# A change to a kernel

A Trainium2 kernel in raw Bass. Each change is traced through the code before it is run; then its result is given, and at the end why.

## The inputs

From the reference program:

~~~python
kernel_name = 'mk_decoder_postln_d1_seqx_r4_29e252'
~~~

The reference program's inputs, by name, type and shape:

~~~text
x: float32 [16, 256, 512]
ctx_2048: float32 [16, 256, 512]
L0_attn_Wq: float32 [512, 512]
L0_attn_bq: float32 [512]
L0_attn_Wk: float32 [512, 512]
L0_attn_bk: float32 [512]
L0_attn_Wv: float32 [512, 512]
L0_attn_bv: float32 [512]
L0_attn_Wo: float32 [512, 512]
L0_attn_bo: float32 [512]
L0_xattn_time_decay: float32 [512]
L0_xattn_time_first: float32 [512]
L0_ffn_W_gate: float32 [16, 512]
L0_ffn_W_qkv: float32 [1536, 512]
~~~

## The kernel

This version passes the check below. Parts that the changes do not touch are left out, as marked.

~~~python
import concourse.bass as bass
from concourse import mybir
from collections import namedtuple
from contextlib import ExitStack
NB, S, D = 16, 256, 512
NH, HD = 16, 32
P = 128
CC = D // P
TT = S // P
NG = 4
HG = NH // NG
VW = 2 * HD
# ... lines 13 to 17 left out
W_Q, W_K, W_V, W_O, W_FQ, W_FK, W_FV = range(7)
NW = 7
PA_JOBS, PA_Q, PA_K, PA_V, PA_WO = 8, 0, 2, 4, 6
PF_JOBS, PF_X2, PF_Q, PF_K, PF_V = 7, 0, 1, 3, 5
A_JOBS, A_M, A_OT = 8, (0, 1, 3, 5), (2, 4, 6, 7)
A_M_FIRST, A_OT_FIRST = (0, 1, 2, 4), (3, 5, 6, 7)
F_JOBS, F_KT, F_M = 5, 0, (1, 2, 3, 4)
F_LINKS, F_LINK_K3, F_LINK_PICKED = 25, 11, 15
A_LINKS, W_LINKS = 5, 1
TILES = 3 * NG
W_JOBS, W_X1J, W_YJ = 4, 0, 2
U_JOBS, U_X2, U_GATE, U_GATE_T = 3, 0, 1, 2
CONSTS = 2
LAST = NB - 1
Rec = namedtuple("Rec", "max e1 e2 d key ev val y")
def build(nc, x_d, xT_d, ctxT_d, weights_d, gate_d, ch_bias_d, row_bias_d, decay_d, first_d, out_d):
    f32, f32r, bf16 = mybir.dt.float32, mybir.dt.float32r, mybir.dt.bfloat16
    ALU, ACT, AX = mybir.AluOpType, mybir.ActivationFunctionType, mybir.AxisListType
    V, A, T, G = nc.vector, nc.scalar, nc.tensor, nc.gpsimd
    ctx = ExitStack()
    with ctx:
# ... lines 39 to 121 left out
        pp = pb("pp")
# ... lines 123 to 126 left out
        pw = pb("pw")
# ... lines 128 to 134 left out
        a_job, a_free, f_job, f_free = sem("a_job"), sem("a_free"), sem("f_job"), sem("f_free")
        pa_job, pa_free, pf_job, pf_free = sem("pa_job"), sem("pa_free"), sem("pf_job"), sem("pf_free")
        pa_hi, pf_hi, ot_hi, x2_hi = sem("pa_hi"), sem("pf_hi"), sem("ot_hi"), sem("x2_hi")
        a_sq, a_max, f_sq, f_max = sem("a_sq"), sem("a_max"), sem("f_sq"), sem("f_max")
        a_mhi, f_mhi = sem("a_mhi"), sem("f_mhi")
        a_sk, a_exp, f_sk, f_exp = sem("a_sk"), sem("a_exp"), sem("f_sk"), sem("f_exp")
        a_pv, a_och, f_pv, f_och = sem("a_pv"), sem("a_och"), sem("f_pv"), sem("f_och")
        a_po, a_norm, f_po, f_norm = sem("a_po"), sem("a_norm"), sem("f_po"), sem("f_norm")
        a_stk = [sem(f"a_stk{g}") for g in range(NG)]
        f_stk = [sem(f"f_stk{g}") for g in range(NG)]
        a_mrow = [sem(f"a_mrow{g}") for g in range(NG)]
        f_mrow = [sem(f"f_mrow{g}") for g in range(NG)]
        w_job, w_free = sem("w_job"), sem("w_free")
        u_job, u_free = sem("u_job"), sem("u_free")
# ... lines 149 to 162 left out
        def first_batch(b):
            return isinstance(b, int) and b == 0
# ... lines 165 to 171 left out
        def x_of(b):
            return x_bufs[b % 3]
        def bank_f(b, job):
            if is_last(b):
                return po if job in (PF_Q + 1, PF_K + 1, PF_V + 1) else pp
            if b == LAST - 1:
                return pw if job == PF_K + 1 else pp
            return pw if job in (PF_K + 1, PF_V + 1) else pp
        def bank_of(b, job):
            if first_batch(b):
# ... lines 182 to 188 stand in the diff
        class Chain:
            def __init__(self, eng, s, per, b):
                self.eng, self.s, self.base, self.per, self.n = eng, s, per * b, per, 0
# ... lines 192 to 194 left out
            def wait(self):
                self.eng.wait_ge(self.s, self.base + self.n)
            def link(self, ins):
                self.mark(ins)
                self.wait()
            def close(self):
                assert self.n == self.per, self.n
        def values_done(b):
            return PA_JOBS * NB if isinstance(b, int) and b == NB else PA_JOBS * b + PA_WO
        block = ctx.enter_context(nc.Block())
        @block.sync
        def _(sp):
            def load_xr_of(b, stk, count):
                for g in range(NG):
                    wait(sp, stk[g], count)
# ... lines 210 to 213 left out
            def stack_max(b, g, job, s_mhi, s_free, mrow):
                wait(sp, s_mhi, NG * b + g + 1)
                for part in range(2):
                    if part:
                        wait(sp, s_free, job + 1)
# ... lines 219 to 221 left out
            def load_ctx(b, c):
                wait(sp, w_den, 2 * (CC * b + c - HC + 1))
                sp.dma_start(w.val[:, c % HC, :], ctxT_d[b, P * c:P * (c + 1)]).then_inc(load_v[c % HC], 16)
            def store(b, x):
                wait(sp, x3_ready, b + 1)
# ... lines 227 to 250 left out
            def max_a(b, g):
                stack_max(b, g, A_JOBS * b + max_job(b, g), a_mhi, a_free, a_mrow)
            def max_f(b, g):
                stack_max(b, g, F_JOBS * b + F_M[g], f_mhi, f_free, f_mrow)
# ... lines 255 to 343 left out
        def _(pe):
# ... lines 345 to 368 left out
            def tokens_out(bank, w, c, hi_t=xt_hi, lo_t=xt_lo, middle=None, at=CC // 2, each=None):
                return products(bank[:, 0:D], tokens(P * c, P, hi_t, lo_t), weight(w, 0, D), middle, at, each)
# ... lines 371 to 404 left out
            def scores_sk(b, g, tiles, mrow, key, s_sk, s_exp, shared):
# ... lines 406 to 408 left out
                for i in tiles:
# ... lines 410 to 428 left out
                    if i < 2:
                        mm = mask(out[:].rearrange("p (h q) -> p h q", h=2)[:, :, 0:P], mask_kq, 2)
                    else:
                        mm = mask(out[:].rearrange("p (h q) -> p h q", h=HG), mask_kq, HG)
                    mm.then_inc(s_sk, 1)
            def values(b, g, value, s_exp, s_norm, s_pv):
                if g:
                    pe.wait_ge(s_norm, NG * b + g)
                pe.wait_ge(s_exp, TILES * b + 3 * (g + 1))
                for pair in range(HG // 2):
                    at = S * pair
# ... lines 440 to 443 left out
                    for j in range(2):
                        k = 2 * pair + j
                        mm = T.matmul(po[VW * j:VW * j + HD + 1, at + P:at + S], value(1, HG * g + k), prob1[:, k, :],
                                      start=False, stop=True, skip_group_check=True)
                mm.then_inc(s_pv, 1)
            def turn(b, g, s_och, s_po):
                pe.wait_ge(s_och, NG * b + g + 1)
                for c in range(TT):
                    for pair in range(HG // 2):
                        at = P * (HG // 2 * c + pair)
                        mm = T.transpose(po[:, at:at + P], o_ch[:, pair, P * c:P * (c + 1)], ident[:])
                mm.then_inc(s_po, 1)
            def out_transpose(b, g):
                pe.wait_ge(a_norm, NG * b + g + 1)
                wait(pe, a_free, A_JOBS * b + out_job(b, g))
                for c in range(TT):
                    mm = T.transpose(pt[:, P * c:P * (c + 1)], o_tok[:, c, :], ident[:])
                mm.then_inc(a_job, 1)
            def turn_half(bank, src, half):
                for i in range(HC):
                    for c in range(TT):
                        ch = P * (HC * half + i)
                        mm = T.transpose(bank[:, S * i + P * c:S * i + P * (c + 1)], src[:, c, ch:ch + P], ident[:])
                return mm
            def x1_transpose(b, half):
                pe.wait_ge(x1_ready, b + 1)
# ... lines 470 to 475 stand in the diff
                if b < LAST - 1:
                    pe.wait_ge(w_free, W_JOBS * (b + 1) + W_X1J + 2)
                elif b == LAST - 1:
                    pe.wait_ge(w_free, W_JOBS * (b + 1) + W_X1J + 1)
                else:
                    pe.wait_ge(w_free, W_JOBS * (b + 1))
                turn_half(pw, x_of(b), 0).then_inc(u_job, 1)
                pe.wait_ge(pa_free, values_done(min(b + 2, NB)))
                wait(pe, pf_free, PF_JOBS * b)
                turn_half(pp, x_of(b), 1).then_inc(pf_job, 1)
            def y_transpose(b, half):
# ... lines 487 to 497 stand in the diff
                        mm = T.transpose(pw[:, at:at + P], w.y[:, i, P * c:P * (c + 1)], ident[:])
                mm.then_inc(w_job, 1)
            def key_a(h, lo, n, rows):
# ... lines 501 to 506 left out
            def project_a(b, job, middle=None):
                each = None
                if first_batch(b):
                    def each(c):
# ... lines 511 to 514 left out
                        if job == PA_WO and c == CC - 1:
                            pe.wait_ge(a_free, A_JOBS * (b + 1))
                        pe.wait_ge(w_split_lo, CC * (W_Q, W_K, W_V, W_O)[job // 2] + c + 1)
                        if job == PA_Q and c == CC - 1:
                            pe.wait_ge(xt_ready, 1)
                    if job == PA_WO:
                        pe.wait_ge(a_free, A_JOBS * b + out_job(b, NG - 2) + 1)
                    elif PA_K <= job < PA_V:
                        pe.wait_ge(pa_free, job - 1)
                    elif job == PA_V + 1:
                        pe.wait_ge(pa_free, PA_K + 2)
                    elif job > PA_WO:
                        pe.wait_ge(pa_free, PA_JOBS * b + job)
                else:
                    if job == PA_Q:
                        pe.wait_ge(xt_ready, b + 1)
# ... lines 531 to 544 stand in the diff
                    mm = tokens_out(bank_of(b, job), W_V, job - PA_V, middle=middle, each=each)
                else:
                    mm = tokens_out((pp, pw)[job - PA_WO], W_O, job - PA_WO, k_hi, k_lo, middle=middle, each=each)
                mm.then_inc(pa_job, 1)
            def project_f(b, job, middle=None):
                if job == PF_Q:
                    pe.wait_ge(u_free, U_JOBS * b + U_X2 + 1)
                weight_split(b, W_FQ if job < PF_K else W_FK if job < PF_V else W_FV)
                bank = bank_f(b, job)
# ... lines 554 to 564 stand in the diff
                    mm = channels_out(bank, W_FQ, job - PF_Q, middle)
# ... lines 566 to 572 stand in the diff
                wait(pe, s_before, before)
                for c in range(TT):
                    mm = T.transpose(pt[0:3 * HD, P * c:P * (c + 1)],
                                     k3[:, c, :, :].rearrange("p a d -> p (a d)").bitcast(f32), ident[:])
# ... lines 577 to 583 stand in the diff
                pe.wait_ge(u_free, U_JOBS * b + U_GATE_T)
                for c in range(TT):
                    mm = T.transpose(pw[:, P * c:P * (c + 1)], logit_t[:, P * c:P * (c + 1)], ident[:])
                mm.then_inc(u_job, 1)
            def sq_a(b, g, *tiles):
                scores_sq(b, g, tiles, a_stk, 96, key_a, a_sq, a_max)
            def sq_f(b, g, *tiles):
                scores_sq(b, g, tiles, f_stk, 48, key_f, f_sq, f_max)
            def sk_a(b, g, *tiles):
                scores_sk(b, g, tiles, a_mrow, key_a, a_sk, a_exp, False)
            def sk_f(b, g, *tiles):
                scores_sk(b, g, tiles, f_mrow, key_f, f_sk, f_exp, True)
            def max_a(b, g, s_before=None, before=0):
                if s_before is None:
                    s_before, before = a_free, A_JOBS * b + max_job(b, g)
                max_transpose(a_max, TILES * b + 3 * (g + 1), s_before, before, a_job)
            def max_f(b, g, s_before=None, before=0):
                if s_before is None:
                    s_before, before = f_free, F_JOBS * b + F_M[g]
                max_transpose(f_max, TILES * b + 3 * (g + 1), s_before, before, f_job)
            def values_a(b, g):
                values(b, g, value_a, a_exp, a_norm, a_pv)
            def values_f(b, g):
                values(b, g, value_f, f_exp, f_norm, f_pv)
            def turn_a(b, g):
                turn(b, g, a_och, a_po)
            def turn_f(b, g):
                turn(b, g, f_och, f_po)
            def iteration(t, last=False):
# ... lines 613 to 748 stand in the diff
                return v_f[:, c, :]
            def opening():
                pe.wait_ge(consts, CONSTS)
                for job in range(PA_WO):
                    project_a(0, job)
                sq_a(0, 0, 0, 1, 2)
                max_a(0, 0)
# ... lines 756 to 758 left out
                for g in range(NG):
# ... lines 760 to 771 left out
                    if g == 0:
                        pe.wait_ge(pa_free, values_done(0))
# ... lines 774 to 781 left out
                pe.wait_ge(a_exp, TILES)
                keep(sk[0], 12)
                x1_transpose(0, 0)
                project_a(1, PA_Q + 1)
                x1_transpose(0, 1)
                project_a(1, PA_K)
                keep(sk[0], 12)
# ... lines 789 to 812 stand in the diff
                x1_transpose(LAST, 1)
                sk_f(b, 3, 2)
                values_f(b, 3)
                b = LAST - 1
                gate_logits(b)
                project_f(b, PF_K)
                gate_transpose(b)
# ... lines 820 to 824 left out
                pe.wait_ge(f_free, F_JOBS * b + F_KT + 1)
                pe.wait_ge(f_max, TILES * b)
# ... lines 827 to 830 left out
                pe.wait_ge(f_exp, TILES * b)
# ... lines 832 to 837 left out
                pe.wait_ge(f_norm, NG * b)
# ... lines 839 to 894 left out
        def _(act):
# ... lines 896 to 910 left out
            def exps_f(b, g, *tiles):
                exps(b, g, tiles, f_sk, f_exp)
# ... lines 913 to 917 left out
            def copy_f(b, g):
                value_copy(b, g, f_pv, f_och)
# ... lines 920 to 926 left out
            def row_hi(job, s_job, s_read, read, s_mhi):
                act.wait_ge(s_job, job + 1)
                wait(act, s_read, read)
                A.activation(max_rows[:, 0, :], pt[0:HG * TT, 0:P], ACT.Copy).then_inc(s_mhi, 1)
            def row_hi_a(b, g, s_read=None, read=0):
                if g:
                    s_read, read = a_mrow[g - 1], 32 * (b + 1)
                row_hi(A_JOBS * b + max_job(b, g), a_job, s_read, read, a_mhi)
            def row_hi_f(b, g, s_read=None, read=0):
                if g:
                    s_read, read = f_mrow[g - 1], 32 * (b + 1)
                row_hi(F_JOBS * b + F_M[g], f_job, s_read, read, f_mhi)
            def carry_exps(b, c):
# ... lines 940 to 942 left out
                else:
                    act.wait_ge(w_free, W_JOBS * b + W_X1J + c // HC + 1)
# ... lines 945 to 951 left out
            def now_exps(b, c):
                d = w.d[:, c % HC, :]
                A.activation(d, d, ACT.Exp, scale=-1.0, bias=now_high[:, 0:1]).then_inc(w_now, 1)
            def x_split_hi(b):
                act.wait_ge(load_xr, 16 * (b + 1))
                wait(act, pf_job, PF_JOBS * (b - 2))
                wait(act, pa_job, PA_JOBS * (b - 1) + PA_WO)
                A.activation(xt_hi[:], x_raw[:], ACT.Copy).then_inc(xt_hi_ready, 1)
            def qk_hi(b, job):
                which, n = (0, job - PA_Q) if job < PA_K else (1, job - PA_K)
                dst = (q_hi, k_hi)[which]
                act.wait_ge(pa_job, PA_JOBS * b + job + 1)
                for i in range(2):
                    c = 2 * n + i
                    e = A.activation(dst[:, c, :], bank_of(b, job)[:, S * i:S * (i + 1)], ACT.Identity,
                                     bias=ch_bias[:, which, c:c + 1])
                e.then_inc(pa_hi, 1)
            def value_out(b, c):
                act.wait_ge(pa_job, PA_JOBS * b + PA_V + c + 1)
                if first_batch(b) and c == 0:
                    act.wait_ge(pa_free, PA_V)
                bank = bank_of(b, PA_V + c)
                A.activation(v_a[:, c, :, 0:HD], bank[:].rearrange("p (h d) -> p h d", h=NH), ACT.Copy)\
                    .then_inc(pa_free, 1)
            def fq_hi(b, n):
                act.wait_ge(pf_job, PF_JOBS * b + PF_Q + n + 1)
                A.activation(q_hi[:, 2 * n:2 * n + 2, :].rearrange("p c t -> p (c t)"), bank_f(b, PF_Q + n)[:], ACT.Copy)\
                    .then_inc(pf_hi, 1)
# ... lines 980 to 985 left out
            def third_norm(b, x):
# ... lines 987 to 991 left out
                        e.then_inc(x3_ready, 1)
                        act.wait_ge(x3_ready, b + c + 1)
                        act.dma_start(out_d[b, P * c:P * (c + 1)], x[:, c, :]).then_inc(stored, 16)
# ... lines 995 to 1074 stand in the diff
                    act.wait_ge(s_job, count)
                    A.activation(xt_hi[:, HC * half:HC * (half + 1), :].rearrange("p c t -> p (c t)"), bank[:],
                                 ACT.Copy).then_inc(x2_hi, 1)
            def load_weight(w):
                act.dma_start(w_raw[:, w, :, :], weights_d[w].rearrange("c p d -> p c d")).then_inc(load_w[w][0], 16)
            def opening():
# ... lines 1081 to 1134 left out
                now_exps(0, 0)
                now_exps(0, 1)
                qk_hi(1, PA_K)
                carry_exps(0, 2)
                now_exps(0, 2)
                qk_hi(1, PA_K + 1)
# ... lines 1141 to 1154 stand in the diff
                fq_hi(LAST - 1, 0)
                exps_f(b, 2, 2)
                now_exps(LAST, 1)
                copy_f(b, 2)
                row_hi_f(b, 3)
                fq_hi(LAST - 1, 1)
# ... lines 1161 to 1220 left out
        def _(dve):
# ... lines 1222 to 1240 left out
            def maxima_a(b, g, *tiles):
                maxima(b, g, tiles or (0, 1, 2), a_sq, a_max)
            def maxima_f(b, g, *tiles):
                maxima(b, g, tiles or (0, 1, 2), f_sq, f_max)
            def rows_a(b, g):
                rows(b, g, a_mhi, a_free)
# ... lines 1247 to 1289 left out
            def divide(b, c):
                dve.wait_ge(w_den, 2 * (CC * b + c) + 1)
                key = w.key[:, c % HC, :]
                V.reciprocal(key, key).then_inc(w_rec, 1)
            def second_residual(b, half, x):
                dve.wait_ge(w_job, W_JOBS * b + W_YJ + half + 1)
                cols = slice(HC * P * half, HC * P * (half + 1))
                V.tensor_tensor(x[:, :, cols], pw[:].rearrange("p (c d) -> p c d", c=TT), x[:, :, cols],
                                ALU.add).then_inc(w_free, 1)
            def second_stats(ch, b, x):
                dve.wait_ge(w_free, W_JOBS * b + W_YJ + 2)
                ln_stats(ch, 1, x)
            def second_norm(b, x):
                ln_apply(1, b, x, x2_ready)
# ... lines 1304 to 1319 left out
            def fq_lo(b, n):
                dve.wait_ge(pf_hi, 2 * b + n + 1)
                V.tensor_tensor(q_lo[:, 2 * n:2 * n + 2, :].rearrange("p c t -> p (c t)"), bank_f(b, PF_Q + n)[:],
                                q_hi[:, 2 * n:2 * n + 2, :].rearrange("p c t -> p (c t)").bitcast(f32),
                                ALU.subtract).then_inc(pf_free, 1)
            def out_lo(b, g):
                dve.wait_ge(ot_hi, NG * b + g + 1)
                V.scalar_tensor_tensor(k_lo[:, g, :], pt[:, 0:S], ch_bias[:, 2, g:g + 1],
                                       k_hi[:, g, :].bitcast(f32), ALU.add, ALU.subtract).then_inc(a_free, 1)
            def normalise_a(ch, b, g):
                if g:
                    dve.wait_ge(a_job, A_JOBS * b + out_job(b, g - 1) + 1)
                normalise(ch, b, g, a_po, a_norm)
            def first_residual(b, c, x):
                if c == 0:
                    dve.wait_ge(xa_ready, b + 1)
                dve.wait_ge(pa_job, PA_JOBS * b + PA_WO + c + 1)
                V.tensor_tensor(x[:, c, :], (pp, pw)[c][:], x[:, c, :], ALU.add).then_inc(pa_free, 1)
# ... lines 1338 to 1340 left out
            def gate_out(b):
                dve.wait_ge(u_job, U_JOBS * b + U_GATE + 1)
                V.tensor_copy(logit_t[0:NH, :], pw[0:NH, 0:S]).then_inc(u_free, 1)
# ... lines 1344 to 1361 left out
            def pick(ch, b, job, c, dst):
                dve.wait_ge(pf_job, PF_JOBS * b + job + c + 1)
                V.tensor_tensor(picked, bank_f(b, job + c)[:].rearrange("p (h d) -> p h d", h=NH),
                                g_ind[:, c, :].unsqueeze(2).to_broadcast([P, NH, HD]), ALU.mult).then_inc(pf_free, 1)
                dve.wait_ge(pf_free, PF_JOBS * b + job + c + 1)
# ... lines 1367 to 1371 left out
            def pick_value(ch, b, c):
                pick(ch, b, PF_V, c, v_sel)
                ch.link(V.tensor_scalar(v_f[:, c, 0:HD], v_sel[:, c, :], g_val[:, c:c + 1], None, ALU.mult))
            def third_residual(ch, b, g, x):
                normalise(ch, b, g, f_po, f_norm)
                dve.wait_ge(f_norm, NG * b + g + 1)
                cols = slice(P * g, P * (g + 1))
                ch.link(V.tensor_tensor(x[:, :, cols], x[:, :, cols], o_tok[:], ALU.add))
            def last_third_residual(b, x):
                ch = Chain(dve, dve_f, F_LINKS, b)
                ch.n = F_LINKS - 3
                third_residual(ch, b, NG - 1, x)
            def third_stats(b, x):
                ch = Chain(dve, dve_f, F_LINKS, b)
                ch.n = F_LINKS - 1
                ln_stats(ch, 2, x)
                ch.close()
            def iteration(t, last=False):
                r, b = t - 1, t - 2
                f = b >= 0
# ... lines 1392 to 1502 stand in the diff
            V.memset(logit_t[:], 0.0).then_inc(dve_once, 1)
            V.memset(w_max[:, :, 0:1], 0.0)
            V.memset(w_e2[:, :, 0:1], 0.0)
# ... lines 1506 to 1511 left out
            def opening():
                cha = Chain(dve, dve_a, A_LINKS, 0)
# ... lines 1514 to 1567 left out
                recurrence_start(0, 2)
                qk_lo(1, PA_K)
                divide(0, 0)
                qk_lo(1, PA_K + 1)
# ... lines 1572 to 1594 stand in the diff
                maxima_f(b, 3, 2)
                rows_f(b, 3)
                divide(LAST, 0)
                third_residual(chf, b, 2, x_of(b))
                fq_lo(r, 1)
                recurrence_start(LAST, 2)
# ... lines 1601 to 1606 left out
                chf = Chain(dve, dve_f, F_LINKS, r)
# ... lines 1608 to 1612 left out
                dve.wait_ge(f_job, F_JOBS * r + F_KT + 1)
                V.tensor_copy(kf_stack[0:3 * HD, :], pt[0:3 * HD, 0:S]).then_inc(f_free, 1)
# ... lines 1615 to 1628 left out
                chy = Chain(dve, dve_w, W_LINKS, LAST)
# ... lines 1630 to 1670 left out
        def _(pool):
# ... lines 1672 to 1749 left out
                products(0, 3)
                split_lo(W_FK)
            def iteration(t, last=False):
# ... lines 1753 to 1764 stand in the diff
                if not last:
# ... lines 1766 to 1780 stand in the diff
                b, r = LAST - 2, LAST - 1
                weighted(LAST, 0)
# ... lines 1783 to 1836 left out
~~~

## The check

Each version is built for the chip and then run in the instruction-level simulator with its race detector on. The run must end, and the outputs must be finite and agree with the reference within bounds. A version can fail by a data race, a semaphore race, a deadlock, NaN or inf, wrong values, a read of memory that it has not written, or a refusal by the build. The simulator fills memory that was never written with NaN and refuses most reads of bytes that still belong to an earlier tile.

## Change 1, to the kernel above

~~~diff
--- before.py
+++ after.py
@@ -182,7 +182,7 @@
                 return (pp, pw, pp, pw, po, pp)[job]
             if isinstance(b, int) and b == 1:
                 return (pp, po, pp, po, pp, pp)[job]
-            return pp
+            return pw if job in (PA_K, PA_V) else pp
         def wait(eng, s, value):
             if not isinstance(value, int) or value > 0:
                 eng.wait_ge(s, value)
@@ -470,6 +470,8 @@
                 wait(pe, w_free, W_JOBS * b + W_X1J + half)
                 if half == 1 and b == LAST:
                     pe.wait_ge(u_free, U_JOBS * (b - 1) + U_X2 + 1)
+                elif half == 1 and b:
+                    pe.wait_ge(pa_free, PA_JOBS * (b + 1) + PA_V + 1)
                 turn_half(pw, x_of(b), half).then_inc(w_job, 1)
             def x2_transpose(b):
                 pe.wait_ge(x2_ready, b + 1)
@@ -487,11 +489,14 @@
                 pe.wait_ge(w_yr, CC * b + HC * (half + 1))
                 pe.wait_ge(w_free, W_JOBS * b + W_YJ + half)
                 if half == 0:
-                    wait(pe, u_free, U_JOBS * b)
+                    if b == LAST:
+                        pe.wait_ge(u_free, U_JOBS * b)
+                    else:
+                        wait(pe, u_free, U_JOBS * (b - 1) + U_X2 + 1)
                     if b == LAST:
                         pe.wait_ge(pf_free, PF_JOBS * (b - 1) + PF_K + 2)
-                else:
-                    wait(pe, pf_free, PF_JOBS * b)
+                elif b:
+                    pe.wait_ge(pf_free, PF_JOBS * (b - 1) + PF_K + 2)
                 for c in range(TT):
                     for i in range(HC):
                         at = HC * P * c + P * i
@@ -531,14 +536,16 @@
                     if job == PA_WO:
                         wait(pe, pf_free, PF_JOBS * (b - 1))
                         pe.wait_ge(a_free, A_JOBS * (b + 1))
-                    if job == PA_WO + 1:
-                        wait(pe, w_free, W_JOBS * b)
                     if isinstance(b, int) and b == 1 and PA_Q < job <= PA_V:
                         pe.wait_ge(pa_free, PA_JOBS * b + job - 1)
+                    elif job < PA_K:
+                        wait(pe, pa_free, PA_JOBS * b + job)
                     elif job < PA_WO:
-                        wait(pe, pa_free, PA_JOBS * b + job)
+                        pe.wait_ge(pa_free, PA_JOBS * b + job - 1)
+                        if job == PA_K:
+                            pe.wait_ge(w_free, W_JOBS * (b - 1) + W_X1J + 1)
                 if job < PA_K:
-                    mm = channels_out(bank_of(b, job), W_Q, job - PA_Q, each=each)
+                    mm = channels_out(bank_of(b, job), W_Q, job - PA_Q, middle, each=each)
                 elif job < PA_V:
                     mm = channels_out(bank_of(b, job), W_K, job - PA_K, middle, each=each)
                 elif job < PA_WO:
@@ -554,11 +561,10 @@
                 if bank is po and job == PF_Q + 1:
                     pe.wait_ge(f_norm, NG * b)
                 if bank is pw and job == PF_K + 1:
-                    if b == LAST - 1:
-                        pe.wait_ge(u_free, U_JOBS * (b + 1))
-                    else:
-                        pe.wait_ge(w_free, W_JOBS * (b + 1) + W_YJ + 1)
+                    pe.wait_ge(u_free, U_JOBS * (b + 1))
                 else:
+                    if bank is pw and job == PF_V + 1:
+                        pe.wait_ge(w_free, W_JOBS * (b + 2))
                     two = job > PF_Q if is_last(b) else job == PF_V if b == LAST - 1 else job >= PF_V
                     pe.wait_ge(pf_free, PF_JOBS * b + (job - 1 if two else job))
                 if job < PF_K:
@@ -566,7 +572,7 @@
                 elif job < PF_V:
                     mm = tokens_out(bank, W_FK, job - PF_K, middle=middle)
                 else:
-                    mm = tokens_out(bank, W_FV, job - PF_V, middle=middle, at=1)
+                    mm = tokens_out(bank, W_FV, job - PF_V, middle=middle)
                 mm.then_inc(pf_job, 1)
             def key_transpose(b, s_before, before):
                 pe.wait_ge(dve_f, F_LINKS * b + F_LINK_K3)
@@ -577,7 +583,9 @@
                 mm.then_inc(f_job, 1)
             def gate_logits(b):
                 pe.wait_ge(u_free, U_JOBS * b + U_GATE)
-                if b == LAST - 1:
+                if b < LAST - 1:
+                    pe.wait_ge(w_free, W_JOBS * (b + 1) + W_YJ + 1)
+                elif b == LAST - 1:
                     pe.wait_ge(w_free, W_JOBS * (b + 1) + W_X1J + 2)
                 products(pw[0:NH, 0:S], lambda c: (gate_hi[:, c, :], gate_lo[:, c, :]), tokens(0, S)).then_inc(u_job, 1)
             def gate_transpose(b):
@@ -613,136 +621,143 @@
                 r, b = t - 1, t - 2
                 f = b >= 0
                 a_done = t + 1
-                def scores():
-                    if b < 1:
-                        pe.wait_ge(a_exp, TILES * t)
+                def first_max():
+                    if b >= 1:
+                        max_a(t, 0, f_free, F_JOBS * b)
                     else:
-                        pe.wait_ge(f_exp, TILES * b)
-                    sk_a(t, 0, 0, 1)
-                    sq_a(t, 1, 2)
-                project_a(t, PA_V + 1, {2: scores})
+                        max_a(t, 0)
+                project_a(t, PA_V + 1, {1: lambda: sq_a(t, 0, 2), 2: first_max})
+                sq_a(t, 1, 0, 1)
+                if f:
+                    x2_transpose(b)
+                sq_a(t, 1, 2)
+                if b < 1:
+                    pe.wait_ge(a_exp, TILES * t)
+                else:
+                    pe.wait_ge(f_exp, TILES * b)
+                sk_a(t, 0, 0, 1)
+                max_a(t, 1)
                 sk_a(t, 0, 2)
-                max_a(t, 1)
-                pe.wait_ge(pa_free, values_done(t))
-                wait(pe, f_norm, NG * b)
-                wait(pe, a_norm, NG * t)
-                values_a(t, 0)
-                sq_a(t, 2, 0, 1)
+                def first_values():
+                    pe.wait_ge(pa_free, values_done(t))
+                    wait(pe, f_norm, NG * b)
+                    wait(pe, a_norm, NG * t)
+                    values_a(t, 0)
+                    y_transpose(r, 0)
+                    sq_a(t, 2, 0, 1)
+                if f:
+                    project_f(b, PF_Q, first_values)
+                else:
+                    first_values()
                 sk_a(t, 1, 0, 1)
                 turn_a(t, 0)
+                sq_a(t, 2, 2)
                 sk_a(t, 1, 2)
                 if f:
-                    x2_transpose(b)
+                    gate_logits(b)
                 out_transpose(t, 0)
-                sq_a(t, 2, 2)
                 values_a(t, 1)
-                if f:
-                    project_f(b, PF_Q, lambda: max_a(t, 2))
+                max_a(t, 2)
+                def second_turn():
+                    sq_a(t, 3, 0, 1)
+                    turn_a(t, 1)
+                    if f:
+                        gate_transpose(b)
+                if f:
+                    project_f(b, PF_Q + 1, second_turn)
                 else:
-                    max_a(t, 2)
-                turn_a(t, 1)
-                if f:
-                    gate_logits(b)
+                    second_turn()
                 sk_a(t, 2, 0, 1)
-                sq_a(t, 3, 0, 1)
+                sq_a(t, 3, 2)
                 sk_a(t, 2, 2)
                 out_transpose(t, 1)
-                if f:
-                    gate_transpose(b)
-                    project_f(b, PF_Q + 1)
-                sq_a(t, 3, 2)
-                values_a(t, 2)
-                y_transpose(r, 0)
-                if f:
-                    project_f(b, PF_K, lambda: max_a(t, 3))
+                def third_values():
+                    max_a(t, 3)
+                    values_a(t, 2)
+                if f:
+                    project_f(b, PF_K, third_values)
                 else:
-                    max_a(t, 3)
+                    third_values()
                 turn_a(t, 2)
-                if f:
-                    project_f(b, PF_K + 1)
-                sk_a(t, 3, 0, 1)
-                out_transpose(t, 2)
-                if f:
-                    project_f(b, PF_V)
-                    key_transpose(b, a_free, A_JOBS * t + A_OT[2] + 1)
-                sk_a(t, 3, 2)
-                if f:
+                def fourth_scores():
+                    sk_a(t, 3, 0, 1)
+                    out_transpose(t, 2)
+                    sk_a(t, 3, 2)
+                if f:
+                    project_f(b, PF_K + 1, fourth_scores)
+                else:
+                    fourth_scores()
+                values_a(t, 3)
+                def fourth_turn():
+                    turn_a(t, 3)
+                    y_transpose(r, 1)
+                    if f:
+                        key_transpose(b, a_free, A_JOBS * t + A_OT[2] + 1)
+                if f:
+                    project_f(b, PF_V, fourth_turn)
                     pe.wait_ge(f_free, F_JOBS * b + F_KT + 1)
-                    wait(pe, a_max, TILES * a_done)
+                    pe.wait_ge(a_max, TILES * a_done)
                     sq_f(b, 0, 0, 1)
-                values_a(t, 3)
-                if f:
-                    sq_f(b, 0, 2)
-                    project_f(b, PF_V + 1, lambda: max_f(b, 0))
-                turn_a(t, 3)
-                if f:
+                else:
+                    fourth_turn()
+                out_transpose(t, 3)
+                if f:
+                    project_f(b, PF_V + 1, lambda: sq_f(b, 0, 2))
+                    max_f(b, 0, a_free, A_JOBS * a_done)
                     sq_f(b, 1, 0, 1)
-                    wait(pe, a_exp, TILES * a_done)
+                project_a(t, PA_WO)
+                def first_scores_f():
+                    pe.wait_ge(a_exp, TILES * a_done)
                     sk_f(b, 0, 0, 1)
-                    wait(pe, f_free, F_JOBS * b + F_M[0] + 1)
-                out_transpose(t, 3)
-                if f:
+                    max_f(b, 1)
                     sk_f(b, 0, 2)
+                if f:
                     sq_f(b, 1, 2)
-                    wait(pe, a_norm, NG * a_done)
+                    project_a(t, PA_WO + 1, first_scores_f)
+                    pe.wait_ge(a_norm, NG * a_done)
                     pe.wait_ge(dve_f, F_LINKS * b + F_LINK_PICKED + 1)
                     values_f(b, 0)
-                    max_f(b, 1, a_free, A_JOBS * a_done)
-                y_transpose(r, 1)
-                project_a(t, PA_WO)
-                if not f:
+                    sq_f(b, 2, 0, 1)
+                else:
                     project_a(t, PA_WO + 1)
-                else:
-                    turn_f(b, 0)
-                    project_a(t, PA_WO + 1, lambda: sk_f(b, 1, 0, 1))
-                    sq_f(b, 2, 0, 1)
-                    sk_f(b, 1, 2)
                 if last:
                     return
-                project_a(t + 1, PA_Q)
-                if f:
-                    sq_f(b, 2, 2)
+                def second_scores_f():
+                    if f:
+                        turn_f(b, 0)
+                        sq_f(b, 2, 2)
+                        sk_f(b, 1, 0, 1)
+                        sk_f(b, 1, 2)
+                project_a(t + 1, PA_Q, second_scores_f)
                 x1_transpose(t, 0)
                 if f:
+                    max_f(b, 2)
                     values_f(b, 1)
-                    max_f(b, 2)
-                project_a(t + 1, PA_Q + 1)
-                if f:
-                    turn_f(b, 1)
+                    sq_f(b, 3, 0, 1)
+                    project_a(t + 1, PA_Q + 1, lambda: turn_f(b, 1))
                     sk_f(b, 2, 0, 1)
-                    sq_f(b, 3, 0, 1)
-                    project_a(t + 1, PA_K, lambda: sk_f(b, 2, 2))
                     sq_f(b, 3, 2)
+                    sk_f(b, 2, 2)
+                else:
+                    project_a(t + 1, PA_Q + 1)
+                def third_values_f():
+                    max_f(b, 3)
                     values_f(b, 2)
-                    max_f(b, 3)
+                if f:
+                    project_a(t + 1, PA_K, third_values_f)
+                    turn_f(b, 2)
+                    project_a(t + 1, PA_K + 1, lambda: sk_f(b, 3, 0, 1))
+                    sk_f(b, 3, 2)
+                    project_a(t + 1, PA_V, lambda: values_f(b, 3))
+                    turn_f(b, 3)
+                    pe.wait_ge(f_max, TILES * (b + 1))
                 else:
                     project_a(t + 1, PA_K)
-                project_a(t + 1, PA_K + 1)
-                if f:
-                    turn_f(b, 2)
-                    sk_f(b, 3, 0, 1)
-                def last_scores_f():
-                    sk_f(b, 3, 2)
-                def values_and_scores():
-                    if f:
-                        values_f(b, 3)
-                    wait(pe, f_max, TILES * (b + 1))
-                    wait(pe, a_max, TILES * (t + 1))
-                    sq_a(t + 1, 0, 0, 1)
-                def turn_and_scores():
-                    if f:
-                        turn_f(b, 3)
-                    sq_a(t + 1, 0, 2)
-                parts = {2: values_and_scores, 3: turn_and_scores}
-                if f:
-                    parts[1] = last_scores_f
-                project_a(t + 1, PA_V, parts)
+                    project_a(t + 1, PA_K + 1)
+                    project_a(t + 1, PA_V)
+                    pe.wait_ge(a_max, TILES * (t + 1))
+                sq_a(t + 1, 0, 0, 1)
                 x1_transpose(t, 1)
-                if f:
-                    max_a(t + 1, 0, f_free, F_JOBS * (b + 1))
-                else:
-                    max_a(t + 1, 0)
-                sq_a(t + 1, 1, 0, 1)
             def value_a(c, h):
                 return v_a[:, c, h, :]
             def value_f(c, h):
@@ -789,24 +804,25 @@
                 project_a(1, PA_K + 1)
                 project_a(1, PA_V)
                 pe.wait_ge(a_max, TILES)
-                sq_a(1, 0, 0, 1, 2)
-                max_a(1, 0)
-                sq_a(1, 1, 0, 1)
+                sq_a(1, 0, 0, 1)
             def ending():
                 b = LAST - 2
+                turn_f(b, 0)
                 sq_f(b, 2, 2)
+                sk_f(b, 1, 0, 1)
+                sk_f(b, 1, 2)
                 x1_transpose(LAST, 0)
+                max_f(b, 2)
                 values_f(b, 1)
-                max_f(b, 2)
+                sq_f(b, 3, 0, 1)
                 x2_transpose(LAST - 1)
                 turn_f(b, 1)
                 sk_f(b, 2, 0, 1)
-                sq_f(b, 3, 0, 1)
+                sq_f(b, 3, 2)
                 project_f(LAST - 1, PF_Q)
                 sk_f(b, 2, 2)
-                sq_f(b, 3, 2)
+                max_f(b, 3)
                 values_f(b, 2)
-                max_f(b, 3)
                 project_f(LAST - 1, PF_Q + 1)
                 turn_f(b, 2)
                 sk_f(b, 3, 0, 1)
@@ -995,80 +1011,85 @@
                 if not is_last(b):
                     e.then_inc(x3_ready, 1)
             def iteration(t, last=False):
-                b = t - 2
+                r, b = t - 1, t - 2
                 f = b >= 0
+                if b >= 1:
+                    row_hi_a(t, 0, f_mrow[NG - 1], 32 * b)
+                else:
+                    row_hi_a(t, 0, a_mrow[NG - 1], 32 * t)
+                if t > 1:
+                    carry_exps(r, 2)
+                value_out(t, 1)
+                if f:
+                    x2_split_hi(b)
                 exps_a(t, 0, 0, 1)
-                value_out(t, 1)
+                row_hi_a(t, 1)
                 exps_a(t, 0, 2)
-                row_hi_a(t, 1)
+                if t > 1:
+                    now_exps(r, 2)
+                    carry_exps(r, 3)
                 copy_a(t, 0)
+                if t > 1:
+                    now_exps(r, 3)
+                if f:
+                    fq_hi(b, 0)
                 exps_a(t, 1, 0, 1)
                 exps_a(t, 1, 2)
-                if f:
-                    x2_split_hi(b)
                 out_hi(t, 0)
+                if b >= 1:
+                    third_norm(b - 1, x_of(b - 1))
                 copy_a(t, 1)
                 row_hi_a(t, 2)
+                if f:
+                    fq_hi(b, 1)
                 exps_a(t, 2, 0, 1)
-                if f:
-                    fq_hi(b, 0)
-                if b >= 1:
-                    third_norm(b - 1, x_of(b - 1))
                 exps_a(t, 2, 2)
                 out_hi(t, 1)
-                if f:
-                    fq_hi(b, 1)
+                row_hi_a(t, 3)
+                if f:
                     gate_sums(b)
                 copy_a(t, 2)
-                row_hi_a(t, 3)
                 exps_a(t, 3, 0, 1)
                 out_hi(t, 2)
                 exps_a(t, 3, 2)
                 copy_a(t, 3)
+                out_hi(t, 3)
                 if f:
                     row_hi_f(b, 0, a_mrow[NG - 1], 32 * (t + 1))
-                    exps_f(b, 0, 0, 1)
-                    exps_f(b, 0, 2)
                 if not last:
                     x_split_hi(t + 1)
-                out_hi(t, 3)
-                if f:
+                if f:
+                    exps_f(b, 0, 0, 1)
+                    row_hi_f(b, 1)
+                    exps_f(b, 0, 2)
                     copy_f(b, 0)
-                    row_hi_f(b, 1)
+                if last:
+                    return
+                if f:
                     exps_f(b, 1, 0, 1)
                     exps_f(b, 1, 2)
-                if last:
-                    return
                 qk_hi(t + 1, PA_Q)
                 if f:
+                    row_hi_f(b, 2)
                     copy_f(b, 1)
-                    row_hi_f(b, 2)
+                carry_exps(t, 0)
+                carry_exps(t, 1)
                 qk_hi(t + 1, PA_Q + 1)
-                carry_exps(t, 0)
                 if f:
                     exps_f(b, 2, 0, 1)
-                carry_exps(t, 1)
+                    exps_f(b, 2, 2)
+                    row_hi_f(b, 3)
+                    copy_f(b, 2)
                 now_exps(t, 0)
-                if f:
-                    exps_f(b, 2, 2)
                 now_exps(t, 1)
                 qk_hi(t + 1, PA_K)
                 if f:
-                    copy_f(b, 2)
-                    row_hi_f(b, 3)
+                    exps_f(b, 3, 0, 1)
                 qk_hi(t + 1, PA_K + 1)
                 if f:
-                    exps_f(b, 3, 0, 1)
                     exps_f(b, 3, 2)
                     copy_f(b, 3)
-                    row_hi_a(t + 1, 0, f_mrow[NG - 1], 32 * (b + 1))
-                else:
-                    row_hi_a(t + 1, 0, a_mrow[NG - 1], 32 * (t + 1))
                 value_out(t + 1, 0)
-                carry_exps(t, 2)
-                now_exps(t, 2)
-                carry_exps(t, 3)
-                now_exps(t, 3)
             def x2_split_hi(b):
                 for half, s_job, count, bank in ((0, u_job, U_JOBS * b + U_X2 + 1, pw),
                                                  (1, pf_job, PF_JOBS * b + PF_X2 + 1, pp)):
@@ -1141,14 +1162,15 @@
                 carry_exps(0, 3)
                 now_exps(0, 3)
                 value_out(1, 0)
-                row_hi_a(1, 0, a_mrow[NG - 1], 32)
                 split_hi(W_FV)
             def ending():
                 b = LAST - 2
+                exps_f(b, 1, 0, 1)
+                exps_f(b, 1, 2)
                 row_hi_f(b, 2)
                 copy_f(b, 1)
+                x2_split_hi(LAST - 1)
                 carry_exps(LAST, 0)
-                x2_split_hi(LAST - 1)
                 exps_f(b, 2, 0, 1)
                 carry_exps(LAST, 1)
                 now_exps(LAST, 0)
@@ -1392,111 +1414,111 @@
                 x_t, x_r, x_b = x_of(t), x_of(r), x_of(b)
                 cha, chy = Chain(dve, dve_a, A_LINKS, t), Chain(dve, dve_w, W_LINKS, r)
                 chf = Chain(dve, dve_f, F_LINKS, b) if f else None
+                if t > 1:
+                    recurrence_start(r, 2)
+                maxima_a(t, 0, 2)
+                if t > 1:
+                    recurrence_start(r, 3)
+                rows_a(t, 0)
+                if b >= 1:
+                    last_third_residual(b - 1, x_of(b - 1))
+                maxima_a(t, 1, 0, 1)
+                if f:
+                    x2_split_lo(b, 0)
+                    x2_split_lo(b, 1)
                 maxima_a(t, 1, 2)
                 if b >= 1:
-                    last_third_residual(b - 1, x_of(b - 1))
+                    third_stats(b - 1, x_of(b - 1))
                 rows_a(t, 1)
-                normalise_a(cha, t, 0)
                 if t > 1:
                     sums(r, 2)
+                second_residual(r, 0, x_r)
                 maxima_a(t, 2, 0, 1)
-                if f:
-                    x2_split_lo(b, 0)
-                    x2_split_lo(b, 1)
-                out_lo(t, 0)
-                maxima_a(t, 2, 2)
-                rows_a(t, 2)
                 if t > 1:
                     sums(r, 3)
-                if b >= 1:
-                    third_stats(b - 1, x_of(b - 1))
-                normalise_a(cha, t, 1)
-                if f:
-                    gate_out(b)
+                if f:
+                    fq_lo(b, 0)
+                normalise_a(cha, t, 0)
+                maxima_a(t, 2, 2)
                 if t > 1:
                     divide(r, 2)
-                if f:
-                    fq_lo(b, 0)
+                out_lo(t, 0)
+                if f:
+                    gate_out(b)
+                rows_a(t, 2)
                 maxima_a(t, 3, 0, 1)
-                out_lo(t, 1)
+                normalise_a(cha, t, 1)
                 if t > 1:
                     divide(r, 3)
                 if f:
                     fq_lo(b, 1)
                 maxima_a(t, 3, 2)
+                out_lo(t, 1)
                 if f:
                     gating(chf, b)
                 rows_a(t, 3)
-                second_residual(r, 0, x_r)
+                normalise_a(cha, t, 2)
                 if f:
                     pick_key(chf, b, 0)
-                normalise_a(cha, t, 2)
+                out_lo(t, 2)
                 if f:
                     pick_key(chf, b, 1)
-                out_lo(t, 2)
+                normalise_a(cha, t, 3)
+                second_residual(r, 1, x_r)
                 if f:
                     dve.wait_ge(f_job, F_JOBS * b + F_KT + 1)
                     V.tensor_copy(kf_stack[0:3 * HD, :], pt[0:3 * HD, 0:S]).then_inc(f_free, 1)
-                    assert chf.n == F_LINK_K3
-                    maxima_f(b, 0)
                     gate_value(chf, b)
+                    maxima_f(b, 0, 0, 1)
+                out_lo(t, 3)
+                if f:
+                    maxima_f(b, 0, 2)
+                    pick_value(chf, b, 0)
                     rows_f(b, 0)
-                    pick_value(chf, b, 0)
-                normalise_a(cha, t, 3)
-                if f:
                     pick_value(chf, b, 1)
                     assert chf.n == F_LINK_PICKED + 1
-                    maxima_f(b, 1)
-                out_lo(t, 3)
+                    maxima_f(b, 1, 0, 1)
+                first_residual(t, 0, x_t)
+                if f:
+                    maxima_f(b, 1, 2)
+                second_stats(chy, r, x_r)
+                chy.close()
                 if f:
                     rows_f(b, 1)
-                second_residual(r, 1, x_r)
-                first_residual(t, 0, x_t)
-                if f:
-                    third_residual(chf, b, 0, x_b)
                 first_residual(t, 1, x_t)
                 first_stats(cha, t, x_t)
                 cha.close()
                 if f:
                     maxima_f(b, 2, 0, 1)
                 ln_apply(0, t, x_t, x1_ready)
-                if f:
+                if last:
+                    return chf
+                if f:
+                    third_residual(chf, b, 0, x_b)
                     maxima_f(b, 2, 2)
-                if last:
-                    second_stats(chy, r, x_r)
-                    chy.close()
-                    return chf
+                second_norm(r, x_r)
                 qk_lo(t + 1, PA_Q)
                 recurrence_start(t, 0)
                 if f:
                     rows_f(b, 2)
                 recurrence_start(t, 1)
                 if f:
+                    maxima_f(b, 3, 0, 1)
                     third_residual(chf, b, 1, x_b)
                 qk_lo(t + 1, PA_Q + 1)
                 if f:
-                    maxima_f(b, 3, 0, 1)
+                    maxima_f(b, 3, 2)
                 sums(t, 0)
-                if f:
-                    maxima_f(b, 3, 2)
-                qk_lo(t + 1, PA_K)
                 if f:
                     rows_f(b, 3)
                 sums(t, 1)
-                second_stats(chy, r, x_r)
-                chy.close()
+                if f:
+                    third_residual(chf, b, 2, x_b)
+                qk_lo(t + 1, PA_K)
+                divide(t, 0)
                 qk_lo(t + 1, PA_K + 1)
-                if f:
-                    third_residual(chf, b, 2, x_b)
-                divide(t, 0)
-                second_norm(r, x_r)
+                divide(t, 1)
                 maxima_a(t + 1, 0, 0, 1)
-                maxima_a(t + 1, 0, 2)
-                rows_a(t + 1, 0)
-                recurrence_start(t, 2)
-                recurrence_start(t, 3)
-                divide(t, 1)
-                maxima_a(t + 1, 1, 0, 1)
             V.memset(v_a[:, :, :, HD:HD + 1], 1.0)
             V.memset(v_f[:, :, HD:HD + 1], 1.0)
             V.memset(po[:], 0.0)
@@ -1572,23 +1594,22 @@
                 divide(0, 1)
                 recurrence_start(0, 3)
                 sums(0, 2)
-                maxima_a(1, 0, 0, 1)
-                maxima_a(1, 0, 2)
-                rows_a(1, 0)
                 sums(0, 3)
                 divide(0, 2)
-                maxima_a(1, 1, 0, 1)
                 divide(0, 3)
+                maxima_a(1, 0, 0, 1)
             def ending(chf):
                 b, r = LAST - 2, LAST - 1
+                third_residual(chf, b, 0, x_of(b))
+                maxima_f(b, 2, 2)
+                second_norm(r, x_of(r))
                 recurrence_start(LAST, 0)
                 rows_f(b, 2)
                 recurrence_start(LAST, 1)
-                second_norm(r, x_of(r))
+                maxima_f(b, 3, 0, 1)
                 third_residual(chf, b, 1, x_of(b))
                 x2_split_lo(r, 0)
                 x2_split_lo(r, 1)
-                maxima_f(b, 3, 0, 1)
                 sums(LAST, 0)
                 fq_lo(r, 0)
                 sums(LAST, 1)
@@ -1753,12 +1774,13 @@
                 r, b = t - 1, t - 2
                 if t > 1:
                     weighted(r, 2)
+                if b >= 1:
+                    inverse_std(b - 1, 2)
+                    third_bias(b - 1)
+                if t > 1:
                     weighted(r, 3)
                     products(r, 2)
                     products(r, 3)
-                if b >= 1:
-                    inverse_std(b - 1, 2)
-                    third_bias(b - 1)
                 quotient(r, 2)
                 quotient(r, 3)
                 add_bo(t, x_of(t))
@@ -1766,15 +1788,14 @@
                     x_split_lo(t + 1)
                 if t == 1:
                     split_lo(W_FV)
+                inverse_std(r, 1)
                 inverse_std(t, 0)
                 if last:
-                    inverse_std(r, 1)
                     return
                 weighted(t, 0)
                 weighted(t, 1)
                 products(t, 0)
                 products(t, 1)
-                inverse_std(r, 1)
                 quotient(t, 0)
                 quotient(t, 1)
             def ending():
~~~

### Trace

1. The hunks in the diff's order.
 - `bank_of`: for batches 2 and up, jobs 2 (PA_K) and 4 (PA_V) move from `pp` to `pw`.
 - `x1_transpose`: a `pa_free` wait is added for half 1 when b is nonzero and not LAST.
 - `y_transpose`: the `u_free` and `pf_free` waits change for `pw`.
 - `project_a`: the `w_free` wait of PA_WO+1 goes. K and V jobs wait one less on `pa_free`. PA_K gains a `w_free` wait, and the Q jobs take `middle`.
 - `project_f`, `gate_logits`: the `pw` waits move between `w_free` and `u_free`, and the V jobs lose `at=1`.
 - PE `iteration`, `opening`, `ending`: reordered. PA_V+1 now has parts at 1 and 2, and batch t+1's opening max moves into the next iteration.
 - ACT, DVE, Pool: the same work is reordered to follow.

2. Banks for a middle batch, b=5: jobs 0..5 use pp, pp, pw, pp, pw, pp. Job 2 on `pw` follows `x1_transpose(4, 0)`. Its wait `W_JOBS * (b - 1) + W_X1J + 1` is 17, the free of that half. Job 3 waits `pa_free` 40+2, which covers job 1 on `pp`. Job 4 waits 43, which covers job 2 on `pw`. Job 5 waits 44, meant to cover job 3 on `pp`.

3. Can the 44 of job 5 be met by the wrong increment? Job 4 no longer waits for job 3's free, and `value_out(5, 0)` waits only `pa_job` 45 before adding to `pa_free`. ACT's value free could therefore arrive before DVE's free of job 3. PE order matters: `project_a(t + 1, PA_V)`, then `sq_a(t + 1, 0, 0, 1)`, then `x1_transpose(t, 1)`, then PA_V+1 in the next iteration. With t=4 the transpose has the new line `pe.wait_ge(pa_free, PA_JOBS * (b + 1) + PA_V + 1)`, which is 45. All five frees are in before job 5 starts, so for batch 2 onward this closes. The last one, batch 15, is covered by `x1_transpose(14, 1)`, as 14 is not LAST.

4. The same wait also protects `pw` for the x1 half: job 4's read of `pw` ends at free 45, before `turn_half(pw, ...)`. That closes too.

5. Batch 1 is different. `bank_of(1, job)` is (pp, po, pp, po, pp, pp), so jobs 4 and 5 both use `pp`. In `project_a`, `PA_Q < job <= PA_V` covers jobs 1 to 4 with `job - 1`. Job 5 fails that test, is not below PA_K, and reaches `pe.wait_ge(pa_free, PA_JOBS * b + job - 1)`, which is 8+4=12. The old line there gave `PA_JOBS * b + job`, 13. The frees of batch 1 run 9 (Q), 10 (Q+1), 11 (K), 12 (K+1), 13 (V, from `value_out(1, 0)`). A value of 12 does not include the read of job 4's `pp`.

6. Is job 4's read ordered before job 5's write some other way? PE runs `project_a(1, PA_V)`, `pe.wait_ge(a_max, TILES)`, `sq_a(1, 0, 0, 1)`, then iteration 1's `project_a(1, PA_V + 1, ...)`. `a_max` 12 is batch 0's maxima. `sq_a(1, 0)` hangs on the query and key stacks, which take no value data; its inner waits are not all printed. The `x1_transpose` wait of step 3 does not help: `x1_transpose(0, 1)` comes before PA_K in `opening`, and `elif half == 1 and b` is false for b=0. The parts at 1 and 2 of PA_V+1 run after its first matmuls have touched the bank.

7. The reader: ACT's opening ends with `carry_exps(0, 3)`, `now_exps(0, 3)`, `value_out(1, 0)`, then `split_hi(W_FV)`. That read of `pp` sits behind the recurrence work, so it can be late. Its only increment is the one of `pa_free` to 13, and the first printed PE wait that includes it is `values_done(1)` = 14 in `first_values`, after job 5 has finished. TensorE would write `pp` while ScalarE may still be reading it. By the Trainium skill's PSUM page, two engines on one bank and quadrant are not arbitrated: it is a collision with bad data.

8. Could 12 itself be ambiguous? DVE's `qk_lo(1, PA_K + 1)` precedes `recurrence_start(0, 3)`, whose output `carry_exps(0, 3)` presumably takes before `value_out(1, 0)`; the body of `carry_exps` is partly left out. If so, 12 is K+1's free and the fault is a plain unordered access. If not, a semaphore ambiguity would stand beside it.

9. The removed `w_free` wait of PA_WO+1: `pw` still holds `y_transpose(r, 1)` until `second_residual(r, 1)`. PA_WO waits `a_free` at `A_JOBS * (b + 1)`, whose last increment is `out_lo(t, 3)`. DVE issues `second_residual(r, 1, x_r)` before `out_lo(t, 3)`, and the skill gives VectorE a strict FIFO. This closes.

10. `y_transpose(0, 0)` in iteration 1 has `U_JOBS * (0 - 1) + 1` = -2, so `wait` skips it; no x2 data exists yet. For t=4, r=3, half 0 waits `u_free` 3*2+1=7, the free of x2 for batch 2, which `x2_transpose(b)` put in `pw` shortly before. The order agrees. `gate_logits(2)` waits `w_free` 4*3+3=15, y half 0 of batch 3, freed by `second_residual(r, 0, x_r)`, which DVE reaches before `gate_out`. Consistent.

11. Deadlock around the new 45-type wait: `value_out(t + 1, 0)` follows `copy_f(b, 3)`, which needs `values_f(b, 3)`, a part inside PA_V and so already issued. For t=1, f is false and ACT reaches it directly. No cycle appears. `row_hi_a(t, 0)` opens the next ACT iteration and needs `max_a(t, 0)`, a part of PA_V+1 on PE, which waits for no later ACT work.

12. Weighing: the middle and late batches have their orders closed by the added waits, and no cycle shows. Batch 1's job 5 lost the count that covered its own bank's previous reader, and nothing printed replaces it. The forecast is a data race on `pp` between `project_a(1, PA_V + 1)` and `value_out(1, 0)`, met early in the run; a semaphore race on `pa_free` is the lesser possibility.

Verdict before the run: it fails with a data race (chance of passing: 14 in 100).

### Result

The version failed with a data race.

~~~text
PsumBankConflict: PSUM bank conflict (core 0): Activation READ(pp) and the earlier PE WRITE(pp) both use PSUM bank 0, partitions 0-31, and nothing orders them: the earlier instruction is PE instruction #485 and engine Activation is only synchronized with PE instructions through #474.
Prior Instruction I-2225 :  PE Matmult out=[dt.float32@pp_set:[[512, 128], [1, 512]]] in=[dt.float32r@w_hi_set+4096:[[14336, 128], [1, 512]], dt.float32r@xt_lo_set+128:[[1024, 128], [1, 128]]] start_tensor_calc=False stop_tensor_calc=False tile_size=(128, 128) tile_position=(0, 0) 
Current Instruction I-13073 : ACT Activation wait:S[pa_job]>=13 out=[dt.float32@v_a_set:[[1056, 128], [33, 16], [1, 32]]] in=[dt.float32@pp_set:[[512, 128], [1, 512]], 0, 1, 0] func=ActivationFunctionType.Copy  update:S[pa_free]++1
~~~

## Trying a fix

Step 5 found it. The Activation waiting `S[pa_job]>=13` is `value_out(1, 0)` reading `pp`; PE #485, beyond the synchronized #474, is a job 5 matmul of batch 1. Its wait of 12 must become 13, the count including that read. Later batches already wait for theirs.

~~~diff
--- before.py
+++ after.py
@@ -542,5 +542,5 @@
                         wait(pe, pa_free, PA_JOBS * b + job)
                     elif job < PA_WO:
-                        pe.wait_ge(pa_free, PA_JOBS * b + job - 1)
+                        pe.wait_ge(pa_free, PA_JOBS * b + (job if job == PA_V + 1 else job - 1))
                         if job == PA_K:
                             pe.wait_ge(w_free, W_JOBS * (b - 1) + W_X1J + 1)
~~~

Job 5 of batch 1 now waits for 13, which needs the frees of all five earlier jobs, `value_out(1, 0)` included. That read needs only job 4 and the opening's recurrence work, so no printed cycle arises. From batch 2 on, `x1_transpose` has already awaited the same count, so nothing new is required. The remaining risk is a second fault in the large reordering, hidden because the run stopped in batch 1. Chance of passing: 76 in 100.

The patched version failed with a semaphore race.

~~~text
SemaphoreRace: Activation (I-13172) increments semaphore 138:pa_free from 20 to 21 and is not ordered after SP (I-199)'s wait for it >= 20, which can be met by DVE (I-15949) (incremented it to 20) and also by this update: on hardware the wait may pass after either.
~~~

### A second try, on top of the first

The first fault is gone; the run now meets one it hid. The 20 is `PA_JOBS * 2 + PA_V`: DVE's `qk_lo(2, PA_K + 1)` frees job 3 and Activation's `value_out(2, 0)` makes 21. The change lowered PE job 4's wait from 20 to 19, so `pa_job` 21 no longer proves that DVE's increment came. Activation could increment first and satisfy SP's wait, likely in a left-out stack load, before that DVE free. In batch 1, step 8's recurrence chain likely gives this order; from batch 2 on, carries 2 and 3 moved behind the value copy. A repair must order Activation's increment after job 3's free. `value_out` already does so for batch 0 through `act.wait_ge(pa_free, PA_V)`; extending it to every batch keeps PE's earlier start, which raising job 4's wait would undo.

~~~diff
--- before.py
+++ after.py
@@ -985,6 +985,6 @@
             def value_out(b, c):
                 act.wait_ge(pa_job, PA_JOBS * b + PA_V + c + 1)
-                if first_batch(b) and c == 0:
-                    act.wait_ge(pa_free, PA_V)
+                if c == 0:
+                    act.wait_ge(pa_free, PA_JOBS * b + PA_V)
                 bank = bank_of(b, PA_V + c)
                 A.activation(v_a[:, c, :, 0:HD], bank[:].rearrange("p (h d) -> p h d", h=NH), ACT.Copy)\
~~~

Activation's own free is number 21, so its wait for 20 can be met only by the earlier frees, and the increment follows the one SP counts. The same holds in each batch. DVE's `qk_lo` needs `qk_hi(t + 1, PA_K + 1)`, issued before `value_out` on Activation, and its preceding printed work needs nothing later, so no cycle is visible. Another ordering lost in left-out lines remains possible in later batches. Chance of passing: 74 in 100.

The patched version passed the check.

The run confirms both patches together; the second was not tested alone, and the patched version was not run on a chip. They cure both orders and keep PE's lowered wait for job 4, but Activation's value copy now waits for DVE's free of job 3. The second try says "carries 2 and 3 moved behind the value copy"; they already followed `value_out(t + 1, 0)` before the change. It also says "A repair must order Activation's increment after job 3's free"; ordering that increment after SP's wait for 20 would have been safe too. That the wait of SP belongs to a stack load rests on left-out lines.

## Why change 1 failed

The rule for the first fault is the Trainium skill's PSUM page: two engines on one bank and quadrant must be ordered. Nothing arbitrates a collision, and colliding readers mostly get wrong data; values may also be overwritten before the read, so results on a chip could be wrong. `wait(pe, pa_free, PA_JOBS * b + job)` protected both places before the change. For the second, an increment that a wait did not count, but that could meet it in place of one it counted, must be ordered after that wait or after the increments it counted.

The trace in hindsight. The forecast was right for the first failure. Step 5 decided it; steps 6 and 7 showed that no other printed wait covers the read.

Step 8 rested on a guess (`presumably`) about the partly left-out body of `carry_exps`, and step 6 on partly unprinted stack waits. No run reported step 8's ambiguity in batch 1, but the second run reported one in batch 2. Step 3 had seen that ACT's value free could arrive before DVE's free of job 3, and closed this for job 5 alone, which holds; it did not ask who else waits for the count between. Step 12's claim that the middle and late batches have their orders closed did not hold for `pa_free`.

The first failing run stopped before it could test the closings in steps 9 to 11. The patched version keeps the waits those steps cite and passed, which bears them out.

To carry over. When a bank assignment changes for most batches and the wait counts are lowered to match, recompute each lowered wait for the batches with their own bank table, and check that it still counts the free of that bank's previous reader, or that another wait orders that read before the write. Where two engines increment the semaphore, check also, for every other wait on it, that each increment the wait does not count, but that could meet it in place of one it counts, comes after the wait or after the increments it counts.
